# A change to a kernel

A Trainium2 kernel in raw Bass. Each change is traced through the code before it is run; then its result is given, and at the end why.

## The inputs

From the reference program:

~~~python
kernel_name = 'mk_recurrent_d1_jaxref_r4_1e742a'
~~~

The reference program's inputs, by name, type and shape:

~~~text
L0_attn_hidden_states: float32 [8, 512, 256]
L0_attn_Wq: float32 [256, 256]
L0_attn_bq: float32 [256]
L0_attn_Wk: float32 [256, 256]
L0_attn_bk: float32 [256]
L0_attn_Wv: float32 [256, 256]
L0_attn_bv: float32 [256]
L0_attn_dist_emb: float32 [511, 16]
L0_attn_Wo: float32 [256, 256]
L0_attn_bo: float32 [256]
L0_attn_ln_gamma: float32 [256]
L0_attn_ln_beta: float32 [256]
L0_ffn_g1: float32 [256]
L0_ffn_be1: float32 [256]
L0_ffn_mix_w: float32 [256, 256]
L0_ffn_mix_b: float32 [256]
L0_ffn_g2: float32 [256]
L0_ffn_be2: float32 [256]
L0_ffn_router_w: float32 [256, 8]
L0_ffn_w1: float32 [8, 256, 1024]
L0_ffn_b1: float32 [8, 1024]
L0_ffn_w2: float32 [8, 1024, 256]
L0_ffn_b2: float32 [8, 256]
~~~

## The kernel

This version passes the check below. Parts that the changes do not touch are left out, as marked.

~~~python
from contextlib import ExitStack
import concourse.bass as bass
from concourse import mybir
F32 = mybir.dt.float32
BF16 = mybir.dt.bfloat16
I32 = mybir.dt.int32
FR = mybir.dt.float32r
ALU = mybir.AluOpType
ACT = mybir.ActivationFunctionType
AX = mybir.AxisListType
P = 128
B, S, E = 8, 512, 256
H, D = 16, 16
M_POS = 256
NE, F = 8, 1024
TOPK = 2
BH = B * H
ST = S // P
NT = B * ST
KC = E // P
FC = F // P
PARTS = 3
TB = 128
TB_SHIFT = 7
NBLK = TOPK * B * S // TB + NE - 1
# ... lines 26 to 31 left out
KS = D * len(PAIRS)
WIN = 2 * S
LT = 4
TILE = S // LT
# ... lines 36 to 44 left out
CAP = B * S + TB
ROWS = NE * CAP + (NBLK - TOPK * B * S // TB) * TB
def after(eng, sem, value):
    if value > 0:
        eng.wait_ge(sem, value)
class Steps:
    def __init__(self, eng, sem, base, spare=None, at=0):
        self.eng, self.sem, self.base, self.n, self.spare, self.at = eng, sem, base, 0, spare, at
# ... lines 53 to 55 left out
    def settle(self):
        self.eng.wait_ge(self.sem, self.base + self.n + self.at)
    def settle_apart(self):
        self.settle()
        self.eng.memset(self.spare, 0.0)
def over_tiles(vec, n):
    return vec.unsqueeze(1).to_broadcast([P, n, E])
def root(nc, step, arg, a, y):
# ... lines 64 to 67 left out
    for _ in range(3):
        step.did(nc.vector.tensor_tensor(a, y, y, ALU.mult))
        step.settle()
        step.did(nc.vector.tensor_tensor(a, a, arg, ALU.mult))
        step.settle()
        step.did(nc.vector.tensor_scalar(a, a, -0.5, 1.5, ALU.mult, ALU.add))
        step.settle()
        step.did(nc.vector.tensor_tensor(y, y, a, ALU.mult))
# ... lines 76 to 82 stand in the diff
            return ctx.enter_context(nc.sbuf_tensor(name, shape, dt))
        def sem(name):
            return ctx.enter_context(nc.semaphore(name))
        ident, tabq, tabk = keep["ident"], keep["tabq"], keep["tabk"]
        xn, xnT, wvm, rms2 = keep["xn"], keep["xnT"], keep["wvm"], keep["rms2"]
        turned = [ctx.enter_context(nc.psum_tensor(f"turned{i}", [P, S], F32)) for i in range(2)]
        prod = [ctx.enter_context(nc.psum_tensor(f"qk_product{i}", [P, S], F32)) for i in range(4)]
        once = ctx.enter_context(nc.psum_tensor("once", [P, 2, E], F32))
        wq, wk, mix, wo = (sb(n, [P, KC, E]) for n in ("wq_sb", "wk_sb", "mix_sb", "wo_plain_sb"))
        cols = keep["cols"]
        rows = sb("rows_sb", [P, 2, E])
        spread = sb("spread", [P, 2, KC, P])
        cvec, bo = keep["cvec"], keep["bo"]
# ... lines 96 to 102 left out
        st, mv, work = sb("stats", [P, PAIR, 6]), sb("mv", [P, PAIR, 2]), sb("work", [P, 3, 2 * PAIR])
# ... lines 104 to 114 left out
        block = ctx.enter_context(nc.Block())
        @block.sync
        def _(sp):
            def load(b):
                sp.dma_start(xn[:, b * ST:(b + 1) * ST], t["x"][b * S:(b + 1) * S].rearrange("(p t) e -> p t e", t=ST)).then_inc(s_x[b], 16)
# ... lines 120 to 129 left out
            sp.dma_start(wvm[:, :, 0:E], t["Wv"].rearrange("(k p) n -> p k n", p=P)).then_inc(s_w, 16)
# ... lines 131 to 137 left out
            sp.dma_start(keep["tri"][:], t["tri"]).then_inc(s_ahead, 16)
            sp.dma_start(keep["rw"][:], t["router_w"].rearrange("(k p) n -> p k n", p=P)).then_inc(s_ahead, 16)
            sp.dma_start(keep["first_row"][:], t["first_row"].partition_broadcast(P)).then_inc(s_ahead, 16)
            sp.dma_start(keep["turn_no"][:], t["turn_no"].partition_broadcast(P)).then_inc(s_ahead, 16)
            def store_xn(b):
                sp.wait_ge(s_xn, b + 1)
                sp.dma_start(t["xn"][b * S:(b + 1) * S].rearrange("(p t) e -> p t e", t=ST), xn[:, b * ST:(b + 1) * ST]).then_inc(s_xs[b], 16)
            store_xn(0)
            store_xn(1)
            for b in range(B):
                for k, done in enumerate((s_p0, s_p1, s_p2)):
                    sp.wait_ge(done, 4 * (b + 1) if k == 0 else b + 1)
                    for c in range(4):
                        at = b * H + (c % 2) * (H // KC)
                        dst = t["parts"][k if c < 2 else 2 * PARTS - 1 - k, :, at:at + H // KC].rearrange("d h s -> h d s")
# ... lines 153 to 161 left out
        def _(pool):
# ... lines 163 to 170 left out
            for k in range(KC):
                step.did(nc.gpsimd.tensor_scalar(wvm[:, k, E:2 * E], mix[:, k], cols[:, 0, k:k + 1], None, ALU.mult))
# ... lines 173 to 177 left out
        def _(act):
# ... lines 179 to 181 left out
            def take_turned(b):
                for k in range(KC):
                    act.wait_ge(s_t, b * KC + k + 1)
                    nc.scalar.copy(xnT[:, b, k], turned[k][:]).then_inc(s_ta, 1)
# ... lines 186 to 191 left out
            def second_part(b):
                act.wait_ge(s_r, 4 * (b + 1))
                nc.scalar.copy(part[b % PRING][1][:], qk[b % 2][:]).then_inc(s_p1, 1)
# ... lines 195 to 206 left out
        def _(dve):
            step = Steps(dve, s_d, 0, spare[:], at=0)
            def statistics(p, half):
                own = xn[:, p * PAIR:(p + 1) * PAIR]
                dve.wait_ge(s_x[2 * p + half], 16)
                for i in range(half * ST, half * ST + ST):
                    step.did(nc.vector.bn_stats(st[:, i], own[:, i]))
            def roots():
                step.settle_apart()
                for i in range(PAIR):
                    step.did(nc.vector.bn_aggr(mv[:, i], st[:, i]))
                step.settle()
                arg, a, y = (work[:, i] for i in range(3))
# ... lines 220 to 225 left out
            def applied(p, half):
                own = xn[:, p * PAIR:(p + 1) * PAIR]
                y = work[:, 2]
                for i in range(half * ST, half * ST + ST):
                    step.did(nc.vector.tensor_scalar(own[:, i], own[:, i], mv[:, i, 0:1], y[:, i:i + 1], ALU.subtract, ALU.mult))
                step.settle()
                nc.vector.memset(spare[:], 0.0).then_inc(s_xn, 1)
            def second_scale(p):
                arg, a, y = (work[:, i] for i in range(3))
                step.did(nc.vector.tensor_tensor(a[:, 0:PAIR], arg[:, 0:PAIR], y[:, 0:PAIR], ALU.mult))
                step.settle()
                step.did(nc.vector.tensor_tensor(rms2[:, p * PAIR:(p + 1) * PAIR], a[:, 0:PAIR], y[:, PAIR:2 * PAIR], ALU.mult))
# ... lines 238 to 256 left out
            statistics(0, 0)
            statistics(0, 1)
            roots()
            applied(0, 0)
            applied(0, 1)
            second_scale(0)
            dve.wait_ge(s_wqk, 16 * 3)
            for p in range(B // 2):
                more = p + 1 < B // 2
                rest(2 * p, 0)
                if more:
                    statistics(p + 1, 0)
                rest(2 * p, 1)
                if more:
                    statistics(p + 1, 1)
# ... lines 272 to 280 left out
                if more:
                    applied(p + 1, 0)
                rest(2 * p + 1, 1)
                rest(2 * p + 1, 2)
                if more:
                    applied(p + 1, 1)
# ... lines 287 to 293 left out
        def _(pe):
            pe.wait_ge(s_id, 16)
            def turn(b):
                pe.wait_ge(s_xn, b + 1)
                after(pe, s_ta, b * KC)
                for k in range(KC):
                    for i in range(ST):
                        last = nc.tensor.transpose(turned[k][:, i * P:(i + 1) * P], xn[:, b * ST + i, k * P:(k + 1) * P], ident[:])
                    last.then_inc(s_t, 1)
            def product(b, c):
# ... lines 304 to 307 left out
                for k in range(KC):
                    last = nc.tensor.matmul(prod[c][:], w[:, k, (c % 2) * P:(c % 2 + 1) * P], xnT[:, b, k],
                                            start=(k == 0), stop=(k == KC - 1))
                last.then_inc(s_qk, 1)
            turn(0)
            pe.wait_ge(s_wqk, 16 * 3)
            for b in range(B):
                for c in range(3):
                    product(b, c)
                if b + 1 < B:
                    turn(b + 1)
                product(b, 3)
                if b == 0:
                    pe.wait_ge(s_w, 16 * 5)
                    pe.wait_ge(s_setup, 2 + KC)
                    for i, w in enumerate((mix, wo)):
                        for k in range(KC):
                            last = nc.tensor.matmul(once[:, i], spread[:, i, k], w[:, k], start=(k == 0), stop=(k == KC - 1))
                    last.then_inc(s_once, 1)
def route(nc, t, keep):
    with ExitStack() as ctx:
        def sb(name, shape, dt=F32):
            return ctx.enter_context(nc.sbuf_tensor(name, shape, dt))
        def sem(name):
            return ctx.enter_context(nc.semaphore(name))
        ident, cols = keep["ident"], keep["cols"]
        xn, xnT, wvm, rms2 = keep["xn"], keep["xnT"], keep["wvm"], keep["rms2"]
        y_slots, pair_w, owner, row_of, fresh = keep["slots"], keep["pair_w"], keep["owner"], keep["row_of"], keep["fresh"]
        slots = sb("row_slots", [P, TOPK, NT], I32)
        shift_f, y_slot_f = sb("shift_f", [P, NE]), sb("y_slot_f", [P, TOPK, NT])
        vm = [ctx.enter_context(nc.psum_tensor(f"v_mix{i}", [P, 2 * E], F32)) for i in range(4)]
        turned = [ctx.enter_context(nc.psum_tensor(f"z_turned{i}", [P, S], F32)) for i in range(2)]
        lg = ctx.enter_context(nc.psum_tensor("logits", [P, PAIR, NE], F32))
        cnt = ctx.enter_context(nc.psum_tensor("counts", [P, 2, NE], F32))
        cvec = keep["cvec"]
        tri, rw, first_row, turn_no = keep["tri"], keep["rw"], keep["first_row"], keep["turn_no"]
        ones = sb("ones", [P, P])
        va = [sb(f"va{i}", [P, ST, E]) for i in range(2)]
        z = [sb(f"z{i}", [P, PAIR, E]) for i in range(ZRING)]
        zT = sb("zT", [P, KC, S])
        st, mv, work = sb("stats2", [P, PAIR, 6]), sb("mv2", [P, PAIR, 2]), sb("work2", [P, 3, PAIR])
        pr, left, top = sb("probs8", [P, PAIR, NE]), sb("rest8", [P, PAIR, NE]), sb("top8", [P, PAIR, 8])
        m8 = sb("m8", [P, PAIR, 1])
        picked = sb("picked", [P, NE, PAIR])
        ranks, before = sb("ranks", [P, NE, PAIR]), sb("before", [P, NE, PAIR])
        inner = [sb(f"inner{i}", [P, NE, PAIR]) for i in range(2)]
        hits = [sb(f"hits{i}", [P, NE, PAIR]) for i in range(2)]
# ... lines 355 to 357 left out
        comb, place = sb("comb", [P, NT, NE]), sb("place", [P, NT, NE])
        first_of, both, slot_f = sb("first_of", [P, NT]), sb("both", [P, PAIR]), sb("slot_f", [P, 2, PAIR])
        all_of = sb("all_of", [P, NT])
        is_first, w_first = sb("is_first", [P, NT, NE]), sb("w_first", [P, NT, NE])
        whole_i, blocks, ends = sb("whole_i", [P, NE], I32), sb("blocks", [P, NE]), sb("ends", [P, NE])
        void_f, void = sb("void_f", [P, NE]), sb("void", [P, NE], I32)
# ... lines 364 to 366 left out
        blank = sb("blank", [P, E])
        by_head = [sb(f"by_head{i}", [KS, H, 2 * TILE], BF16) for i in range(2)]
        by_row = sb("by_row", [KS, 2 * TILE, BH], BF16)
        spare = sb("spare2", [P, 1])
        s_one, s_blank = sem("ones_set"), sem("blank_set")
        s_vm, s_va, s_x2 = sem("v_mix_product"), sem("v_taken"), sem("x2_ready")
# ... lines 373 to 389 stand in the diff
                if b >= 2:
# ... lines 391 to 408 stand in the diff
            def shifted(b):
                own = slice(b * ST, (b + 1) * ST)
                nc.gpsimd.tensor_tensor(xn[:, own], xn[:, own], over_tiles(cvec[:], ST), ALU.add).then_inc(s_xc, 1)
            def store_x1(b):
                pool.wait_ge(s_x2, (b + 1) * ST)
                pool.dma_start(t["x1"][b * S:(b + 1) * S].rearrange("(p t) e -> p t e", t=ST), xn[:, b * ST:(b + 1) * ST]).then_inc(s_x1, 16)
# ... lines 415 to 418 left out
            for p in range(B // 2):
                if 0 < p < 3:
                    store_x1(2 + 2 * p)
                    store_x1(3 + 2 * p)
                pool.wait_ge(s_slot, p + 1)
# ... lines 424 to 447 stand in the diff
                    if k == 0:
                        after(act, s_lg, b)
                    nc.scalar.activation(zT[:, k], turned[k][:], ACT.Identity, bias=cols[:, 3, k:k + 1],
                                         scale=cols[:, 2, k:k + 1]).then_inc(s_za, 1)
# ... lines 452 to 484 stand in the diff
        def _(dve):
            v = Steps(dve, s_d, 0, spare[:], at=0)
            def then(ins):
                v.did(ins)
                v.settle()
            def residual(b):
                for i in range(ST):
                    n = b * ST + i
                    dve.wait_ge(s_va, n + 1)
                    if i == 0:
# ... lines 495 to 501 stand in the diff
                    v.did(nc.vector.bn_stats(st[:, i], own[:, i]))
                v.settle_apart()
                for i in range(PAIR):
                    v.did(nc.vector.bn_aggr(mv[:, i], st[:, i]))
                v.settle()
# ... lines 507 to 513 stand in the diff
            def shift(p):
                dve.wait_ge(s_lg, 2 * (p + 1))
                then(nc.vector.tensor_reduce(m8[:], lg[:], AX.X, ALU.max))
                nc.vector.tensor_tensor(pr[:], lg[:], m8[:].to_broadcast([P, PAIR, NE]), ALU.subtract).then_inc(s_sh, 1)
            def choose(p):
                own = slice(p * PAIR, (p + 1) * PAIR)
# ... lines 520 to 522 left out
                v.did(nc.vector.tensor_tensor(pr[:], pr[:], m8[:].to_broadcast([P, PAIR, NE]), ALU.mult))
                v.settle_apart()
                for i in range(PAIR):
                    v.did(nc.vector.max(top[:, i], pr[:, i]))
                v.settle()
                v.did(nc.vector.memset(top[:, :, TOPK:8], -1.0))
                v.settle_apart()
                for i in range(PAIR):
# ... lines 531 to 534 left out
                v.did(nc.vector.tensor_tensor(comb[:, own], pr[:], hit[:].rearrange("p e t -> p t e"), ALU.mult))
                then(nc.vector.tensor_tensor_scan(ranks[:].rearrange("p e t -> p (e t)"), ones[:, 0:NE * PAIR],
# ... lines 537 to 539 left out
                nc.vector.tensor_tensor(here[p % 2][:], ranks[:, :, PAIR - 1], before[:, :, 0], ALU.subtract).then_inc(s_here, 1)
                then(nc.vector.tensor_tensor(inner[p % 2][:], before[:], before[:, :, 0:1].to_broadcast([P, NE, PAIR]), ALU.subtract))
            def place_pair(p):
                own = slice(p * PAIR, (p + 1) * PAIR)
# ... lines 544 to 550 left out
                at = place[:, own].rearrange("p t e -> p e t")
                then(nc.vector.tensor_tensor(at, inner[p % 2][:], base[:].unsqueeze(2).to_broadcast([P, NE, PAIR]), ALU.add))
                then(nc.vector.tensor_tensor(at, at, hits[p % 2][:], ALU.mult))
                then(nc.vector.tensor_reduce(first_of[:, own], place[:, own], AX.X, ALU.max))
                then(nc.vector.tensor_reduce(both[:], place[:, own], AX.X, ALU.add))
                v.did(nc.vector.tensor_scalar(slot_f[:, 0], first_of[:, own], -1.0, None, ALU.add))
                then(nc.vector.tensor_tensor(slot_f[:, 1], both[:], first_of[:, own], ALU.subtract))
                then(nc.vector.tensor_scalar(slot_f[:, 1], slot_f[:, 1], -1.0, None, ALU.add))
# ... lines 559 to 565 stand in the diff
                then(nc.vector.tensor_tensor(void_f[:], cnt[:, 1], first_row[:], ALU.add))
                then(nc.vector.tensor_scalar(void_f[:], void_f[:], -1.0, None, ALU.add))
                nc.vector.tensor_copy(void[:], void_f[:]).then_inc(s_void, 1)
                then(nc.vector.tensor_scalar(whole_i[:], whole_i[:], TB_SHIFT, None, ALU.logical_shift_right))
                then(nc.vector.tensor_copy(blocks[:], whole_i[:]))
                then(nc.vector.tensor_tensor_scan(ends[:], ones[:, 0:NE], blocks[:], 0.0, ALU.mult, ALU.add))
# ... lines 572 to 577 left out
                then(nc.vector.tensor_scalar(begun[:], begun[:], float(TB), None, ALU.mult))
                then(nc.vector.scalar_tensor_tensor(row_f[:], owner_f[:], float(CAP), begun[:], ALU.mult, ALU.add))
# ... lines 580 to 586 left out
                then(nc.vector.scalar_tensor_tensor(shift_f[:], shift_f[:], float(TB), first_row[:], ALU.mult, ALU.subtract))
                then(nc.vector.tensor_scalar(is_first[:], place[:], 0.0, None, ALU.is_gt))
                then(nc.vector.scalar_tensor_tensor(w_first[:], is_first[:], 1.0, shift_f[:].unsqueeze(1).to_broadcast([P, NT, NE]),
# ... lines 590 to 598 left out
                then(nc.vector.tensor_tensor(is_first[:], place[:], first_of[:].unsqueeze(2).to_broadcast([P, NT, NE]), ALU.is_equal))
                then(nc.vector.tensor_tensor(w_first[:], comb[:], is_first[:], ALU.mult))
                then(nc.vector.tensor_reduce(pair_w[:, 0], w_first[:], AX.X, ALU.add))
                then(nc.vector.tensor_tensor(w_first[:], comb[:], w_first[:], ALU.subtract))
                then(nc.vector.tensor_reduce(pair_w[:, 1], w_first[:], AX.X, ALU.add))
            nc.vector.memset(ones[:], 1.0).then_inc(s_one, 1)
# ... lines 605 to 655 stand in the diff
                for i in range(ST):
                    for k in range(KC):
# ... lines 658 to 663 stand in the diff
                after(pe, s_slot, p)
                last = nc.tensor.matmul(cnt[:, 0], tri[:], here[p % 2][:], start=True, stop=(p == 0))
                if p:
                    pe.wait_ge(s_tot, p)
# ... lines 668 to 688 stand in the diff
            pe.wait_ge(s_slot, B // 2)
            nc.tensor.matmul(cnt[:, 1], ones[:], total[:], start=True, stop=True).then_inc(s_cnt, 1)
def experts(nc, t, keep, sems):
    with ExitStack() as ctx:
        def sb(name, shape, dt=F32):
            return ctx.enter_context(nc.sbuf_tensor(name, shape, dt))
        def sem(name):
            return sems.enter_context(nc.semaphore(name))
        ident, owner, tabq, tabk = keep["ident"], keep["owner"], keep["tabq"], keep["tabk"]
        row_of, cols, fresh = keep["row_of"], keep["cols"], keep["fresh"]
        up = [ctx.enter_context(nc.psum_tensor(f"up{i}", [P, FC // 2, TB], F32)) for i in range(2)]
        dn = ctx.enter_context(nc.psum_tensor("dn", [P, E], F32))
        tp = ctx.enter_context(nc.psum_tensor("tp", [P, KC, TB], F32))
        rl = [ctx.enter_context(nc.psum_tensor(f"rl{i}", [P, 2, 512], F32)) for i in range(2)]
# ... lines 703 to 710 left out
        xT = [sb(f"rowsT{i}", [P, KC, TB]) for i in range(2)]
        hid = sb("hid", [P, FC, TB])
        qst = sb("qrows_sb", [KS, PIECES, PIECE, BH], BF16)
        kst = [sb(f"krows_sb{i}", [KS, PIECE, BH], BF16) for i in range(KRING)]
        by_head, both = keep["late_by_head"], keep["square"]
        by_row = both[0:KS].bitcast(BF16).rearrange("k a (c h) -> k (a c) h", h=BH)
# ... lines 717 to 729 left out
        s_br, s_bs = sem("late_by_row_ready"), sem("late_by_row_stored")
# ... lines 731 to 749 left out
        def rel_stored(eng):
            for i in range(SRING):
                eng.wait_ge(s_os[i], 16 * len(range(i, TILES * UNITS, SRING)))
        def y_stored(eng):
            for i in range(2):
                eng.wait_ge(s_ys[i], 16 * len(range(i, NBLK, 2)))
        def products_read(eng):
            eng.wait_ge(s_y, NBLK)
            eng.wait_ge(s_qa, TILES * UNITS)
        def sync(sp):
            def load_k(x):
                after(sp, s_kp, (x - KRING + 1) * PER_PIECE)
                tile, p = x // PIECES, x % PIECES
                for at, row, n in RUNS[1]:
                    src = t["stack"][tile % LT].rearrange("q d l h -> (q d) l h")[row:row + n, p * PIECE:(p + 1) * PIECE]
                    sp.dma_start(kst[x % KRING][at:at + n], src).then_inc(s_kl[x % KRING], 16)
            def load_q(lt, p):
                for at, row, n in RUNS[0]:
                    src = t["stack"][lt].rearrange("q d l h -> (q d) l h")[row:row + n, p * PIECE:(p + 1) * PIECE]
                    sp.dma_start(qst[at:at + n, p], src).then_inc(s_ql[p], 16)
            for b in range(B):
# ... lines 771 to 776 stand in the diff
                load_q(0, p)
            sp.wait_ge(s_br, B)
            for i in range(2):
                dst = t["stack"][2 + i].rearrange("q d l h -> (q d) l h")
                sp.dma_start(dst, by_row[:, i * TILE:(i + 1) * TILE]).then_inc(s_bs, 16)
            sp.wait_ge(s_bs, 16 * 2)
# ... lines 783 to 796 left out
        def gpsimd(pool):
            def load_rows(jb, slot):
                row = row_at(jb)
                pool.dma_start(xr[slot][:], t["sorted"][bass.ds(row, TB)]).then_inc(s_x[slot], 16)
            def load_first(jb, slot, e1):
                pool.dma_start(first[slot][:], t["w1"][bass.ds(e1, 1)].rearrange("o p f -> p (o f)"), cond=is_fresh(jb)).then_inc(s_w1[slot], 16)
            def load_second(jb, slot, e1):
                pool.dma_start(second[slot][:], t["w2"][bass.ds(e1, 1)].rearrange("o p f -> p (o f)"), cond=is_fresh(jb)).then_inc(s_w2[slot], 16)
            def is_fresh(jb):
                if jb < 2:
                    return None
                return pool.value_load(fresh[0:1, bass.ds(jb, 1)], min_val=0, max_val=1)
            def owner_of(jb):
                return pool.value_load(owner[0:1, bass.ds(jb, 1)], min_val=0, max_val=NE - 1)
            def row_at(jb):
                return pool.value_load(row_of[0:1, bass.ds(jb, 1)], min_val=0, max_val=ROWS - TB)
# ... lines 813 to 817 left out
            for jb in range(NBLK):
# ... lines 819 to 828 left out
                pool.dma_start(t["ysorted"][bass.ds(jb * TB, TB)], yo[slot][:]).then_inc(s_ys[slot], 16)
            y_stored(pool)
            rel_stored(pool)
        def scalar(act):
            def relative(jb, spot):
                for side, tile, u, r in due(jb, spot):
                    if side == 0:
                        act.wait_ge(s_kp, tile * UNITS + u + 1)
                        if tile == 0 and u == 0:
                            act.wait_ge(s_bs, 16 * 2)
# ... lines 839 to 844 left out
                        nc.scalar.copy(dst, src).then_inc(s_kc, 1)
# ... lines 846 to 857 left out
        def vector(dve):
# ... lines 859 to 872 left out
            def repack(b):
                dve.wait_ge(s_bh[b % 2], 16 * (b // 2 + 1))
                nc.vector.tensor_copy(by_row[:, :, b * H:(b + 1) * H], by_head[b % 2][:].rearrange("k h l -> k l h")).then_inc(s_br, 1)
            take_rows(0)
            for jb in range(NBLK):
                slot = jb % 2
                for b in range(sum(REPACKS[:jb]), sum(REPACKS[:jb + 1])):
                    repack(b)
# ... lines 881 to 890 left out
        def tensor(pe):
            def relative(jb, spot):
                for side, tile, u, r in due(jb, spot):
# ... lines 894 to 904 left out
                    for i in range(UN):
                        at = u * UN + i
                        dst = rl[r][:, i // 4, i % 4 * TILE:(i % 4 + 1) * TILE]
                        if side == 0:
                            lhs = kst[x % KRING][:, at % PIECE]
                            rhs = tabk[:, bass.ds((S - 1) - (rt * TILE + at) + lt * TILE, TILE)]
                        else:
                            lhs = qst[:, at // PIECE, at % PIECE]
                            rhs = tabq[:, bass.ds((S - 1) - (lt * TILE + at) + rt * TILE, TILE)]
                        last = nc.tensor.matmul(dst, lhs, rhs, start=True, stop=True)
                    last.then_inc((s_kp, s_qp)[side], 1)
            def turn_rows(jb):
# ... lines 917 to 919 left out
                for k in range(KC):
                    last = nc.tensor.transpose(tp[:, k], xr[slot][:, k * P:(k + 1) * P], ident[:])
                last.then_inc(s_tp, 1)
# ... lines 923 to 950 left out
def attention(nc, t, keep, sems, before):
    with ExitStack() as ctx:
        def sb(name, shape, dt=F32):
            return ctx.enter_context(nc.sbuf_tensor(name, shape, dt))
        def sem(name):
            return sems.enter_context(nc.semaphore(name))
        ident, slots, pair_w = keep["ident"], keep["slots"], keep["pair_w"]
        HG = 4
# ... lines 959 to 966 left out
        pt = [ctx.enter_context(nc.psum_tensor(f"pt{i}", [P, S], F32)) for i in range(2)]
        cx = [ctx.enter_context(nc.psum_tensor(f"cx{i}", [P, S], F32)) for i in range(2)]
        rows_ps = ctx.enter_context(nc.psum_tensor("recip_rows_ps", [P, S], F32))
        wo_ps = ctx.enter_context(nc.psum_tensor("wo_ps", [P, 2, E], F32))
# ... lines 971 to 993 left out
        st, mv, work = sb("att_stats", [P, ST, 6]), sb("att_mv", [P, ST, 2]), sb("att_work", [P, 3, ST])
# ... lines 995 to 1000 left out
        s_sc, s_su, s_e = sem("scores_done"), sem("scores_taken"), sem("exp_done")
# ... lines 1002 to 1012 left out
        def sync(sp):
# ... lines 1014 to 1041 left out
            for half in range(2):
                sp.wait_ge(s_fin, 2 * half + 2)
                dst = t["out"][(B - 1) * S:B * S].rearrange("(p t) e -> p t e", t=ST)
                sp.dma_start(dst[:, 2 * half:2 * half + 2], hh[:, 2 * half:2 * half + 2]).then_inc(s_end, 16)
            sp.wait_ge(s_end, 32)
        def gpsimd(pool):
# ... lines 1048 to 1061 left out
            def gather(b, half):
                for i in range(2):
                    for k in range(TOPK):
                        at = b * ST + half * 2 + i
                        pool.indirect_dma_start(yg[:, i, k], None, t["ysorted"],
                                                bass.IndirectOffsetOnAxis(slots[:, k, at:at + 1], 0),
                                                bounds_check=NBLK * TB - 1, oob_is_err=False).then_inc(s_yg, 16)
            step = Steps(pool, s_pl, 0, at=0)
            def add_experts(b, half):
                pool.wait_ge(s_yg, (b * ST + half * 2 + 2) * 32)
# ... lines 1072 to 1077 left out
                for k, done in enumerate((s_y1, s_yu)):
                    if k:
                        pool.wait_ge(s_y1, b * 2 + half + 1)
                    own = ax[b % 2][:, half * 2:half * 2 + 2]
                    nc.gpsimd.tensor_tensor(own, own, yg[:, :, k], ALU.add).then_inc(done, 1)
# ... lines 1083 to 1118 left out
            def reload(b):
                after(pool, s_hh, 2 * b)
                pool.dma_start(xo[:], t["xn"][b * S:(b + 1) * S].rearrange("(p t) e -> p t e", t=ST)).then_inc(s_xo, 16)
# ... lines 1122 to 1140 left out
        def scalar(act):
# ... lines 1142 to 1148 left out
            def take(n, r):
# ... lines 1150 to 1152 left out
                nc.scalar.copy(turned(n // HG, n % HG, r), pt[r % 2][:]).then_inc(s_pa, 1)
# ... lines 1154 to 1167 left out
        def vector(dve):
            nc.vector.memset(one_row[:], 1.0).then_inc(s_zero, 1)
            def score(n, i):
# ... lines 1171 to 1174 left out
                dve.wait_ge(s_sc, n * ST + i + 1)
# ... lines 1176 to 1201 left out
            def add_rest(b, half):
                dve.wait_ge(s_wo, b * 2 + half + 1)
# ... lines 1204 to 1206 left out
                nc.vector.tensor_tensor(hh[:, 2 * half:2 * half + 2], wo_ps[:], xo[:, 2 * half:2 * half + 2], ALU.add).then_inc(s_hh, 1)
            stat = Steps(dve, s_st, 0, at=0)
            def statistics(b, half):
                dve.wait_ge(s_hh, b * 2 + half + 1)
                for i in range(2 * half, 2 * half + 2):
                    stat.did(nc.vector.bn_stats(st[:, i], hh[:, i]))
                stat.settle()
                nc.vector.memset(spare[:, ST:ST + 1], 0.0)
                for i in range(2 * half, 2 * half + 2):
                    stat.did(nc.vector.bn_aggr(mv[:, i], st[:, i]))
                stat.settle()
            def seed(b):
                ve, a, y = (work[:, i] for i in range(3))
# ... lines 1220 to 1224 left out
            def finish_last():
                ve, a, y = (work[:, i] for i in range(3))
# ... lines 1227 to 1245 left out
            for n in range(HEADS):
                b, h, g, j = n // H, n % H, n // HG, n % HG
# ... lines 1248 to 1259 left out
                if b and h in adds:
                    add_rest(b - 1, adds.index(h))
                if b and h in stats:
                    statistics(b - 1, stats.index(h))
# ... lines 1264 to 1267 left out
            for half in range(2):
                add_rest(B - 1, half)
                statistics(B - 1, half)
            seed(B - 1)
            finish_last()
        def tensor(pe):
            before["products_read"](pe)
            def score(n, i):
# ... lines 1276 to 1279 left out
                nc.tensor.matmul(sc[i % 2][:], qs[g % 2][:, j].rearrange("k (p t) -> k t p", t=ST)[:, i], ks[g % 2][:, j], start=True,
                                 stop=True).then_inc(s_sc, 1)
            def turn(n, r):
                if r == 0:
                    pe.wait_ge(s_e, (n + 1) * ST)
                after(pe, (s_pa, s_pd)[r % 2], n * 2 + r // 2)
                for i in range(ST):
                    last = nc.tensor.transpose(pt[r % 2][:, i * P:(i + 1) * P], sm[n % HG][:, i, r * P:(r + 1) * P], ident[:])
                last.then_inc(s_pt, 1)
            def context(g, r):
# ... lines 1290 to 1296 left out
                for k in range(HG):
                    v = vs[o % 2][:, r, (g % 2 * HG + k) * 2 * D:(g % 2 * HG + k + 1) * 2 * D]
                    last = nc.tensor.matmul(cx[o % 2][32 * k:32 * (k + 1)], v, turned(g, k, r), start=(r == 0 and g % 2 == 0),
                                            stop=(r == ST - 1 and g % 2 == 1), skip_group_check=True)
                if r == ST - 1:
                    last.then_inc(s_cx, 1)
            def recip_rows(o):
                pe.wait_ge(s_er, o + 1)
                after(pe, s_rc, o)
                for i in range(ST):
                    last = nc.tensor.matmul(rows_ps[:, i * P:(i + 1) * P], ex[:, o % 2, i], ident[:],
                                            start=True, stop=True, skip_group_check=True)
                last.then_inc(s_bc, 1)
            def project(b, i, half):
                if half == 0:
# ... lines 1312 to 1317 left out
                for k in (half,):
                    last = nc.tensor.matmul(wo_ps[:, i % 2], cT[b % 2][:, k, i * P:(i + 1) * P], wo[:, k],
                                            start=(k == 0), stop=False, skip_group_check=True)
                if half:
                    last = nc.tensor.matmul(wo_ps[:, i % 2], one_row[:], bo[0:1], start=False, stop=True, skip_group_check=True)
                if half and i % 2:
                    last.then_inc(s_wo, 1)
# ... lines 1325 to 1327 left out
            for n in range(HEADS):
                b, h, g, j = n // H, n % H, n // HG, n % HG
                for i in range(ST):
                    if n + AHEAD < HEADS:
                        score(n + AHEAD, i)
                    turn(n, i)
# ... lines 1334 to 1342 left out
            for i in range(ST):
                for half in range(2):
                    project(B - 1, i, half)
        return dict(sync=sync, gpsimd=gpsimd, scalar=scalar, vector=vector, tensor=tensor)
def program(nc, t):
    with ExitStack() as ctx:
        def sb(name, shape, dt=F32):
            return ctx.enter_context(nc.sbuf_tensor(name, shape, dt))
        keep = {
            "ident": sb("ident", [P, P]),
            "cols": sb("cols_sb", [P, 5, KC]),
            "tabq": sb("tabq", [KS, WIN], BF16),
            "tabk": sb("tabk", [KS, WIN], BF16),
# ... lines 1356 to 1361 stand in the diff
            blocks = dict(keep, owner=owner, fresh=fresh, row_of=row_of)
            with nc.sbuf_tensor("xn_all", [P, NT, E], F32) as xn, nc.sbuf_tensor("xnT_all", [P, B, KC, S], F32) as xnT, \
                    nc.sbuf_tensor("wv_mix", [P, KC, 2 * E], F32) as wvm, nc.sbuf_tensor("rms2", [P, NT], F32) as rms2, \
                    nc.sbuf_tensor("tri_sb", [P, P], F32) as tri, nc.sbuf_tensor("router_sb", [P, KC, NE], F32) as rw, \
                    nc.sbuf_tensor("first_row", [P, NE], F32) as first_row, nc.sbuf_tensor("turn_no", [P, NBLK], F32) as turn_no, \
                    nc.sbuf_tensor("cvec", [P, E], F32) as cvec:
                early = dict(blocks, xn=xn, xnT=xnT, wvm=wvm, rms2=rms2, tri=tri, rw=rw, first_row=first_row, turn_no=turn_no, cvec=cvec)
                project(nc, t, early)
                route(nc, t, early)
            with nc.sbuf_tensor("late_by_head0", [KS, H, 2 * TILE], BF16) as late0, nc.sbuf_tensor("late_by_head1", [KS, H, 2 * TILE], BF16) as late1, \
                    nc.sbuf_tensor("square", [P, TILE, TILE], F32) as both, ExitStack() as sems:
# ... lines 1373 to 1375 left out
                block = sems.enter_context(nc.Block())
# ... lines 1377 to 1396 left out
def kernel(**inputs):
# ... lines 1398 to 1404 left out
    row = dist + M_POS - 1
    row = np.where(row < 0, row + emb.shape[0], row)
    row = np.clip(row, 0, emb.shape[0] - 1)
    tabq = emb[row].T
# ... lines 1409 to 1412 left out
    arrays = {
# ... lines 1414 to 1426 left out
        "first_row": (np.arange(NE) * CAP + 1).astype(np.float32), "Wo": a["L0_attn_Wo"],
# ... lines 1428 to 1436 left out
    for name, shape, dt in (("parts", (2 * PARTS, D, BH, S), BF16), ("stack", (LT, 2 * PARTS, D, TILE, BH), BF16),
                            ("xn", (B * S, E), F32), ("va", (B * S, E), F32), ("x1", (B * S, E), F32),
                            ("sorted", (ROWS, E), F32), ("ysorted", (NBLK * TB, E), F32),
# ... lines 1440 to 1445 left out
~~~

## The check

Each version is built for the chip and then run in the instruction-level simulator with its race detector on. The run must end, and the outputs must be finite and agree with the reference within bounds. A version can fail by a data race, a semaphore race, a deadlock, NaN or inf, wrong values, a read of memory that it has not written, or a refusal by the build. The simulator fills memory that was never written with NaN and refuses most reads of bytes that still belong to an earlier tile.

## Change 1, to the kernel above

~~~diff
--- before.py
+++ after.py
@@ -76,7 +76,8 @@
         step.settle()
 PAIR = 2 * ST
 PRING = 3
-ZRING = 2
+ZRING = 3
+BY_ACT, BY_DVE = (0, 1, 2, 3, 5, 7), (4, 6)
 def project(nc, t, keep):
     with ExitStack() as ctx:
         def sb(name, shape, dt=F32):
@@ -373,17 +374,20 @@
         s_d, s_z, s_tz, s_za = sem("route_steps"), sem("z_ready"), sem("z_turned"), sem("zT_ready")
         s_lg, s_sh, s_ex = sem("logits_ready"), sem("logits_shifted"), sem("exp8_done")
         s_here, s_cnt, s_tot, s_slot = sem("hits_counted"), sem("counts_ready"), sem("total_ready"), sem("slots_ready")
-        s_xc = sem("xn_shifted")
-        s_void, s_fill, s_sc = sem("void_ready"), sem("void_filled"), sem("rows_scattered")
+        s_xc, s_clear = sem("xn_shifted"), sem("void_cleared")
+        s_void, s_fill, s_sc = sem("void_ready"), sem("idle_filled"), [sem(f"rows_scattered{i}") for i in range(B // 2)]
         s_vs = [sem(f"va_stored{i}") for i in range(2)]
         s_x1 = sem("x1_stored")
         s_bh = [sem(f"by_head_loaded{i}") for i in range(2)]
-        s_ba, s_bd, s_bs = sem("by_row_by_act"), sem("by_row_by_dve"), sem("by_row_stored")
+        s_ba, s_bd, s_bs = sem("by_row_by_act"), sem("by_row_by_dve"), keep["stack_stored"]
         block = ctx.enter_context(nc.Block())
         def repack_done(eng, b):
-            eng.wait_ge((s_ba, s_bd)[b % 2], b // 2 + 1)
-        def repacked(b):
-            return by_row[:, :, b * H:(b + 1) * H], by_head[b % 2][:].rearrange("k h l -> k l h")
+            if b in BY_ACT:
+                eng.wait_ge(s_ba, 2 * BY_ACT.index(b) + 2)
+            else:
+                eng.wait_ge(s_bd, BY_DVE.index(b) + 1)
+        def repacked(b, h, n):
+            return by_row[:, :, b * H + h:b * H + h + n], by_head[b % 2][:, h:h + n].rearrange("k h l -> k l h")
         @block.sync
         def _(sp):
             for b in range(B):
@@ -391,18 +395,20 @@
                     repack_done(sp, b - 2)
                 src = t["parts"].rearrange("q d h s -> (q d) h s")[:, b * H:(b + 1) * H, 0:2 * TILE]
                 sp.dma_start(by_head[b % 2][:], src).then_inc(s_bh[b % 2], 16)
+            sp.wait_ge(s_void, 1)
+            for e in range(NE):
+                row = sp.value_load(void[0:1, e:e + 1], min_val=0, max_val=NE * CAP - TB)
+                for i in range(TB // P):
+                    sp.dma_start(t["sorted"][bass.ds(row + i * P, P)], blank[:]).then_inc(s_clear, 16)
             for b in range(B - 2, B):
                 repack_done(sp, b)
             for i in range(2):
                 dst = t["stack"][i].rearrange("q d l h -> (q d) l h")
                 sp.dma_start(dst, by_row[:, i * TILE:(i + 1) * TILE]).then_inc(s_bs, 16)
-            sp.wait_ge(s_bs, 16 * 2)
+            sp.wait_ge(s_clear, 16 * NE * (TB // P))
         @block.gpsimd
         def _(pool):
             nc.gpsimd.memset(blank[:], 0.0).then_inc(s_blank, 1)
-            def clear(row):
-                for i in range(TB // P):
-                    pool.dma_start(t["sorted"][bass.ds(row + i * P, P)], blank[:]).then_inc(s_fill, 16)
             pool.wait_ge(s_blank, 1)
             idle = t["sorted"][NE * CAP:ROWS].rearrange("(n p) e -> p n e", p=P)
             pool.dma_start(idle, blank[:].unsqueeze(1).to_broadcast([P, (ROWS - NE * CAP) // P, E])).then_inc(s_fill, 16)
@@ -424,24 +430,24 @@
                 for i in range(p * PAIR, (p + 1) * PAIR):
                     for k in range(TOPK):
                         pool.indirect_dma_start(t["sorted"], bass.IndirectOffsetOnAxis(slots[:, k, i:i + 1], 0),
-                                                z[p % ZRING][:, i % PAIR], None, bounds_check=NE * CAP - 1, oob_is_err=False).then_inc(s_sc, 16)
-            pool.wait_ge(s_void, 1)
-            for e in range(NE):
-                row = pool.value_load(void[0:1, e:e + 1], min_val=0, max_val=NE * CAP - TB)
-                clear(row)
+                                                z[p % ZRING][:, i % PAIR], None, bounds_check=NE * CAP - 1, oob_is_err=False).then_inc(s_sc[p], 16)
             pool.wait_ge(s_x1, 16 * B)
-            pool.wait_ge(s_sc, 16 * TOPK * NT)
-            pool.wait_ge(s_fill, 16 * (NE * (TB // P) + 1))
+            for p in range(B // 2):
+                pool.wait_ge(s_sc[p], 16 * TOPK * PAIR)
+            pool.wait_ge(s_fill, 16)
         @block.scalar
         def _(act):
-            def take_v(b):
+            def take_v(b, i):
+                act.wait_ge(s_vm, b * ST + i + 1)
+                if i == 0:
+                    after(act, s_vs[b % 2], 16 * (b // 2))
+                nc.scalar.copy(va[b % 2][:, i], vm[i][:, 0:E]).then_inc(s_va, 1)
+                if i == ST - 1:
+                    act.wait_ge(s_va, (b + 1) * ST)
+                    act.dma_start(t["va"][b * S:(b + 1) * S].rearrange("(p t) e -> p t e", t=ST), va[b % 2][:]).then_inc(s_vs[b % 2], 16)
+            def take_all(b):
                 for i in range(ST):
-                    act.wait_ge(s_vm, b * ST + i + 1)
-                    if i == 0:
-                        after(act, s_vs[b % 2], 16 * (b // 2))
-                    nc.scalar.copy(va[b % 2][:, i], vm[i][:, 0:E]).then_inc(s_va, 1)
-                act.wait_ge(s_va, (b + 1) * ST)
-                act.dma_start(t["va"][b * S:(b + 1) * S].rearrange("(p t) e -> p t e", t=ST), va[b % 2][:]).then_inc(s_vs[b % 2], 16)
+                    take_v(b, i)
             def take_turned(b):
                 for k in range(KC):
                     act.wait_ge(s_tz, b * KC + k + 1)
@@ -452,33 +458,52 @@
             def exponents(p):
                 act.wait_ge(s_sh, p + 1)
                 nc.scalar.activation(pr[:], pr[:], ACT.Exp).then_inc(s_ex, 1)
-            def repack(b):
+            def repack(b, half):
                 act.wait_ge(s_bh[b % 2], 16 * (b // 2 + 1))
-                nc.scalar.copy(*repacked(b)).then_inc(s_ba, 1)
-            take_v(0)
-            take_v(1)
-            repack(0)
-            take_v(2)
-            take_v(3)
+                nc.scalar.copy(*repacked(b, half * (H // 2), H // 2)).then_inc(s_ba, 1)
+            take_all(0)
+            repack(0, 0)
+            take_all(1)
+            repack(0, 1)
+            take_all(2)
+            repack(1, 0)
+            take_all(3)
+            repack(1, 1)
             take_turned(0)
+            take_v(4, 0)
+            take_v(4, 1)
             take_turned(1)
-            repack(2)
-            take_v(4)
+            take_v(4, 2)
+            take_v(4, 3)
+            take_v(5, 0)
+            take_v(5, 1)
             exponents(0)
+            take_v(5, 2)
+            take_v(5, 3)
+            repack(2, 0)
             take_turned(2)
+            take_v(6, 0)
+            take_v(6, 1)
             take_turned(3)
-            take_v(5)
-            take_v(6)
-            repack(4)
+            take_v(6, 2)
+            take_v(6, 3)
+            take_v(7, 0)
+            take_v(7, 1)
             exponents(1)
+            take_v(7, 2)
+            take_v(7, 3)
+            repack(2, 1)
             take_turned(4)
             take_turned(5)
-            take_v(7)
-            repack(6)
+            repack(3, 0)
             exponents(2)
             take_turned(6)
             take_turned(7)
             exponents(3)
+            repack(3, 1)
+            for b in BY_ACT[4:]:
+                for half in range(2):
+                    repack(b, half)
             for i in range(2):
                 act.wait_ge(s_vs[i], 16 * B // 2)
         @block.vector
@@ -495,7 +520,7 @@
                         dve.wait_ge(s_xc, b + 1)
                     nc.vector.scalar_tensor_tensor(xn[:, n], vm[i][:, E:2 * E], rms2[:, n:n + 1], xn[:, n],
                                                    ALU.mult, ALU.add).then_inc(s_x2, 1)
-            def normalized(p):
+            def statistics(p):
                 own = xn[:, p * PAIR:(p + 1) * PAIR]
                 dve.wait_ge(s_x2, (p + 1) * PAIR)
                 for i in range(PAIR):
@@ -507,7 +532,10 @@
                 arg, a, y = (work[:, i] for i in range(3))
                 then(nc.vector.tensor_scalar(arg, mv[:, :, 1], EPS_LN, None, ALU.add))
                 root(nc, v, arg, a, y)
-                after(dve, s_sc, 16 * TOPK * PAIR * (p - ZRING + 1))
+            def applied(p):
+                own, y = xn[:, p * PAIR:(p + 1) * PAIR], work[:, 2]
+                if p >= ZRING:
+                    dve.wait_ge(s_sc[p - ZRING], 16 * TOPK * PAIR)
                 for i in range(PAIR):
                     nc.vector.tensor_scalar(z[p % ZRING][:, i], own[:, i], mv[:, i, 0:1], y[:, i:i + 1],
                                             ALU.subtract, ALU.mult).then_inc(s_z, 1)
@@ -559,7 +587,7 @@
                 nc.vector.tensor_copy(slots[:, :, own], slot_f[:]).then_inc(s_slot, 1)
             def repack(b):
                 dve.wait_ge(s_bh[b % 2], 16 * (b // 2 + 1))
-                nc.vector.tensor_copy(*repacked(b)).then_inc(s_bd, 1)
+                nc.vector.tensor_copy(*repacked(b, 0, H)).then_inc(s_bd, 1)
             def finish():
                 dve.wait_ge(s_cnt, B // 2 + 1)
                 then(nc.vector.tensor_scalar(whole_i[:], cnt[:, 1], float(TB - 1), None, ALU.add))
@@ -605,51 +633,54 @@
             dve.wait_ge(s_one, 1)
             residual(0)
             residual(1)
-            normalized(0)
+            statistics(0)
             residual(2)
+            applied(0)
             residual(3)
-            normalized(1)
-            repack(1)
+            statistics(1)
+            residual(4)
+            applied(1)
             shift(0)
             choose(0)
-            residual(4)
+            residual(5)
             place_pair(0)
-            residual(5)
-            normalized(2)
-            repack(3)
+            statistics(2)
+            residual(6)
+            applied(2)
             shift(1)
             choose(1)
-            residual(6)
+            residual(7)
             place_pair(1)
-            residual(7)
-            normalized(3)
-            repack(5)
+            statistics(3)
+            applied(3)
             shift(2)
             choose(2)
             place_pair(2)
-            repack(7)
             shift(3)
             choose(3)
             place_pair(3)
+            repack(BY_DVE[0])
             finish()
+            for b in BY_DVE[1:]:
+                repack(b)
         @block.tensor
         def _(pe):
-            def v_and_mix(b):
-                for i in range(ST):
-                    n = b * ST + i
-                    after(pe, s_va, n - ST + 1)
-                    after(pe, s_x2, n - ST + 1)
-                    for k in range(KC):
-                        last = nc.tensor.matmul(vm[i][:], xnT[:, b, k, i * P:(i + 1) * P], wvm[:, k],
-                                                start=(k == 0), stop=(k == KC - 1))
-                    last.then_inc(s_vm, 1)
-            def logits(b):
+            def v_and_mix(b, i):
+                n = b * ST + i
+                after(pe, s_va, n - ST + 1)
+                after(pe, s_x2, n - ST + 1)
+                for k in range(KC):
+                    last = nc.tensor.matmul(vm[i][:], xnT[:, b, k, i * P:(i + 1) * P], wvm[:, k],
+                                            start=(k == 0), stop=(k == KC - 1))
+                last.then_inc(s_vm, 1)
+            def turn(b):
                 pe.wait_ge(s_z, (b + 1) * ST)
                 after(pe, s_za, b * KC)
                 for k in range(KC):
                     for i in range(ST):
                         last = nc.tensor.transpose(turned[k][:, i * P:(i + 1) * P], z[b // 2 % ZRING][:, b % 2 * ST + i, k * P:(k + 1) * P], ident[:])
                     last.then_inc(s_tz, 1)
+            def logits(b):
                 pe.wait_ge(s_za, (b + 1) * KC)
                 if b % 2 == 0:
                     after(pe, s_sh, b // 2)
@@ -658,6 +689,12 @@
                         last = nc.tensor.matmul(lg[:, b % 2 * ST + i], zT[:, k, i * P:(i + 1) * P], rw[:, k],
                                                 start=(k == 0), stop=(k == KC - 1))
                 last.then_inc(s_lg, 1)
+            def pair_beside(p, b):
+                for half in range(2):
+                    turn(2 * p + half)
+                    for i in range(2 * half, 2 * half + 2):
+                        v_and_mix(b, i)
+                    logits(2 * p + half)
             def counts(p):
                 pe.wait_ge(s_one, 1)
                 pe.wait_ge(s_here, p + 1)
@@ -668,21 +705,19 @@
                     last = nc.tensor.matmul(cnt[:, 0], ones[:], total[:], start=False, stop=True)
                 last.then_inc(s_cnt, 1)
             for b in range(4):
-                v_and_mix(b)
-            logits(0)
-            logits(1)
-            v_and_mix(4)
-            logits(2)
-            logits(3)
+                for i in range(ST):
+                    v_and_mix(b, i)
+            pair_beside(0, 4)
+            for i in range(ST):
+                v_and_mix(5, i)
             counts(0)
-            v_and_mix(5)
-            v_and_mix(6)
-            logits(4)
-            logits(5)
+            pair_beside(1, 6)
+            for i in range(ST):
+                v_and_mix(7, i)
             counts(1)
-            v_and_mix(7)
-            logits(6)
-            logits(7)
+            for b in range(4, B):
+                turn(b)
+                logits(b)
             counts(2)
             counts(3)
             pe.wait_ge(s_tot, B // 2)
@@ -771,6 +806,7 @@
                 after(sp, s_br, b - 1)
                 src = t["parts"].rearrange("q d h s -> (q d) h s")[:, b * H:(b + 1) * H, 2 * TILE:4 * TILE]
                 sp.dma_start(by_head[b % 2][:], src).then_inc(s_bh[b % 2], 16)
+            sp.wait_ge(keep["stack_stored"], 16 * 2)
             for x in range(KRING):
                 load_k(x)
             for p in range(PIECES):
@@ -1356,6 +1392,7 @@
             "slots": sb("slots", [P, TOPK, NT], I32),
             "pair_w": sb("pair_w", [P, TOPK, NT]),
             "bo": sb("bo_all", [P, E]),
+            "stack_stored": ctx.enter_context(nc.semaphore("stack_stored")),
         }
         with nc.sbuf_tensor("owner", [P, NBLK], I32) as owner, nc.sbuf_tensor("fresh", [P, NBLK], I32) as fresh, \
                 nc.sbuf_tensor("row_of", [P, NBLK], I32) as row_of:
~~~

### Trace

1. Hunks in order.
- Constants: ZRING 2→3 (a third `z`), BY_ACT and BY_DVE.
- Semaphores: new `s_clear`; `s_sc` becomes four; `s_bs` becomes `keep["stack_stored"]`. `repack_done` and `repacked` are rewritten, with half copies over heads.
- SP: takes over the clearing of void rows; its end wait on `s_bs` becomes one on `s_clear`.
- Pool: loses the clearing; waits on four `s_sc` and on `s_fill` 16.
- ACT: `take_v` per i, repack by halves, new order.
- DVE: `normalized` is split into `statistics` and `applied`; new order; repacks of 4 and 6 only.
- PE: `v_and_mix(b, i)`, `turn` apart from `logits`, `pair_beside`.
- Experts SP: a wait on `stack_stored` 32 before `load_k`. Program: that semaphore is created.

2. Space. Does the third `z` fit? It adds 8*256*4 = 8192 B. Outside route: 512+40+2048+2048+256+256+1024, plus three of 71*4 = 852, gives 7036. `early`: 32768+32768+4096+128+512+64+32+284+1024 = 71676, total 78712. Route's printed tensors: about 46500 up to `blank`, then `by_head` 16384, `by_row` 65536, `spare` 4, so 128420. Sum 207132 against about 208 KiB. About 5.7 KB remains for lines 355-357 and 364-366, which are left out; vectors of 71 and 8 columns fit there. The total cannot be closed, but nothing printed exceeds it.

3. Repack counts. ACT's order is 0,0; 0,1; 1,0; 1,1; 2,0; 2,1; 3,0; 3,1; then 5 and 7 by halves. BY_ACT.index gives thresholds 2, 4, 6, 8, 10, 12 for b=0,1,2,3,5,7, the exact running counts. DVE: b=4 gives 1, b=6 gives 2. SP's load 4 waits `s_ba` 6, load 5 waits 8, load 6 waits `s_bd` 1, load 7 waits `s_ba` 10. Each buffer is emptied before its reload. The final waits for b=6 (`s_bd` 2) and b=7 (`s_ba` 12) cover every column of `by_row`, since each engine's counts rise in order. Halves write columns b*16+h to +8: shapes [96,256,8] on both sides.

4. Can these waits lock? DVE `repack(4)` needs load 4, which needs ACT's repack(2,1), placed after exponents(1) and not dependent on `place_pair(3)`. `repack(6)` needs load 6, released by `repack(4)` earlier on DVE. SP reaches `wait_ge(s_void, 1)` after load 7, which needs repack(5), last on ACT but dependent only on load 5. No cycle.

5. PE, ACT, DVE first trips. PE does n=0..15, each after `s_va` and `s_x2` of n-3. DVE: residual 0, 1, statistics(0), residual(2), applied(0) (`s_z` 8), residual(3). PE turn(0) needs `s_z` 4; v(4,0) needs `s_x2` 13, from residual(3); logits(0) needs `s_za` 2. ACT's order take_turned(0), v(4,0), v(4,1), take_turned(1), v(4,2), v(4,3) matches. take_turned(1) waits `s_lg` 1, and logits(0) precedes turn(1).
DVE then needs `s_va` 20 for residual(4), all taken before exponents(0); shift(0) needs `s_lg` 2. choose(0) needs exponents(0), which ACT reaches after v(5,1); PE's v(5,0), v(5,1) need `s_x2` 17, 18 from residual(4). No cycle.

6. Middle and last trips. counts(0) needs `s_here` 1 from choose(0). turn(2) needs `s_z` 12, from applied(1), before shift(0). v(6,*) needs `s_x2` 21..24 from residual(5). ACT takes v(7,0), v(7,1) before exponents(1); these need residual(6), which precedes shift(1). place_pair(1) needs counts(1), after v(7,3), whose `s_x2` 28 is from residual(6). Then turn(4) has `s_z` 20 from applied(2); turn(6) needs 28 from applied(3), before shift(2), and logits(6) needs `s_sh` 3, from shift(2), which waits only `s_lg` 6. counts(2) follows logits(7), which needs take_turned(7) after exponents(2). All advance.

7. Ring of z. applied(3) overwrites z[0] after `s_sc[0]` 256 = 16*2*8, the full count of pair 0's scatters. The Trainium skill's DMA page says only the full count means the data has landed, and that a shared in-flight semaphore can fill early; the split avoids that. PE's turn(0), turn(1) reads ended before `s_lg` 2, which shift(0) awaited. Pool reaches pair 0's scatter on `s_slot` 1, well before applied(3), so no lock.

8. Split of `normalized`. Could `mv` or `work` be overwritten before use? statistics(1) comes after applied(0), statistics(2) after applied(1), and likewise for 3. `root` closes with `step.settle()`, so y is settled. residual(2) and residual(4) touch only their own `xn` tiles.

9. PSUM. vm 4, turned 2, lg 1, cnt 1 make 8 banks. vm[i] is rewritten after both `s_va` and `s_x2` of n-4; DVE reads only after ACT's `s_va`. turned waits `s_za` (b)*KC; lg waits `s_sh`; zT is guarded by `after(act, s_lg, b)`. Ordered.

10. Clearing on SP. `blank` is written by Pool, and SP never waits `s_blank`. Pool waits `s_blank` before its later `shifted`, whose `s_xc` DVE waits; DVE's `s_void` reaches SP, so the chain is closed. `void` is written by the instruction that raises `s_void`. Rows: e*CAP+count to +128. Scatters go below count, so they are disjoint though unordered with pairs 1..3; the idle fill starts at NE*CAP. For e=7 the row is at most NE*CAP-128, in bounds. A plain DMA at a register address is no SWDGE-only feature. `s_clear` ends at 8*16 = 128, as awaited.

11. `by_row` outlives its scope: the store's end is no longer awaited in route. Which expert tensors overlay it? In route it starts near 78712+62900 = 141.6 KB plus hidden bytes. In experts, from 7036: two late tiles 16384 and `square` 65536 reach 88956, so the early `by_head` loads and repacks lie below. Weights of 32768 B, if in lines 703-710, with rows, `xT` 2048 and `hid` 4096, end near 132 KB. Then `qst` 32768 and `kst` overlay it, and both are filled by SP after `wait_ge(keep["stack_stored"], 16 * 2)`. Relative products and their staging follow from those loads. Where the output tile `yo` lies is left out; if above `kst`, its first write could be unordered.

12. `stack_stored` lives in program scope, with 32 increments from two stores and one wait for 32. The stack reads of tiles 0 and 1 are on SP after that wait. The other route semaphores still get full end waits.

13. Weighing: no lock, count error or unwritten read appears. The riskiest access is the late read of `by_row`, closed for the visible overlays by the wait on `stack_stored` before `load_k`; the remaining risk is a race with an expert tile whose place is unseen. The likely forecast is a pass.

Verdict before the run: it passes the check (chance of passing: 68 in 100).

### Result

The version passed the check. It also gave the right result on a Trainium2 chip.

## Why change 1 passed

A near version failed with a semaphore race:

~~~text
SemaphoreRace: DVE (I-1898) waits for semaphore $157 rows_scattered >= 256, which can be met by Pool (I-1109) (incremented it to 16), Pool (I-1112) (incremented it to 32), Pool (I-1115) (incremented it to 48), Pool (I-1118) (incremented it to 64), Pool (I-1121) (incremented it to 80), Pool (I-1124) (incremented it to 96), Pool (I-1127) (incremented it to 112), Pool (I-1130) (incremented it to 128), Pool (I-1133) (incremented it to 144), Pool (I-1136) (incremented it to 160), Pool (I-1139) (incremented it to 176), Pool (I-1142) (incremented it to 192), Pool (I-1145) (incremented it to 208), Pool (I-1148) (incremented it to 224), Pool (I-1151) (incremented it to 240), Pool (I-1154) (incremente [cut]
~~~

From that version to this one (the hunks that bear on the fault; 4 others are left out):

~~~diff
--- before.py
+++ after.py
@@ -375,6 +375,6 @@
         s_lg, s_sh, s_ex = sem("logits_ready"), sem("logits_shifted"), sem("exp8_done")
         s_here, s_cnt, s_tot, s_slot = sem("hits_counted"), sem("counts_ready"), sem("total_ready"), sem("slots_ready")
-        s_xc = sem("xn_shifted")
-        s_void, s_fill, s_sc = sem("void_ready"), sem("void_filled"), sem("rows_scattered")
+        s_xc, s_clear = sem("xn_shifted"), sem("void_cleared")
+        s_void, s_fill, s_sc = sem("void_ready"), sem("idle_filled"), [sem(f"rows_scattered{i}") for i in range(B // 2)]
         s_vs = [sem(f"va_stored{i}") for i in range(2)]
         s_x1 = sem("x1_stored")
@@ -431,7 +431,9 @@
                     for k in range(TOPK):
                         pool.indirect_dma_start(t["sorted"], bass.IndirectOffsetOnAxis(slots[:, k, i:i + 1], 0),
-                                                z[p % ZRING][:, i % PAIR], None, bounds_check=NE * CAP - 1, oob_is_err=False).then_inc(s_sc, 16)
+                                                z[p % ZRING][:, i % PAIR], None, bounds_check=NE * CAP - 1, oob_is_err=False).then_inc(s_sc[p], 16)
             pool.wait_ge(s_x1, 16 * B)
-            pool.wait_ge(s_sc, 16 * TOPK * NT)
+            for p in range(B // 2):
+                pool.wait_ge(s_sc[p], 16 * TOPK * PAIR)
+            pool.wait_ge(s_fill, 16)
         @block.scalar
         def _(act):
@@ -533,5 +535,6 @@
             def applied(p):
                 own, y = xn[:, p * PAIR:(p + 1) * PAIR], work[:, 2]
-                after(dve, s_sc, 16 * TOPK * PAIR * (p - ZRING + 1))
+                if p >= ZRING:
+                    dve.wait_ge(s_sc[p - ZRING], 16 * TOPK * PAIR)
                 for i in range(PAIR):
                     nc.vector.tensor_scalar(z[p % ZRING][:, i], own[:, i], mv[:, i, 0:1], y[:, i:i + 1],
~~~

The easiest place to break is the reuse of `z[0]`. With `ZRING = 3`, `applied(3)` overwrites the tile that pair 0's 16 scatters read. It stands after `place_pair(1)` in the DVE order, so `s_slot` is already 2 and Pool may have pair 1's scatters in flight.

The near version waited there on one shared `s_sc` for 16*2*8*(3-3+1) = 256. Pair 1's increments can fill that count before pair 0 is finished. The message reports this wait, `rows_scattered >= 256`. Its list is cut inside the sixteenth entry, the last of pair 0's increments, so the other contributor is not printed. It can only be pair 1, because pair 2's scatters wait for `place_pair(2)`, which stands after `applied(3)`.

The rule comes from the message and from the Trainium skill's DMA page: completions of several DMAs in flight on one semaphore can mix, and only a full count tells that data has landed. Here `.then_inc(s_sc[p], 16)` and `dve.wait_ge(s_sc[p - ZRING], 16 * TOPK * PAIR)` give each pair its own semaphore, so 256 is exactly pair 0's total.

The kernel before the change used a shared `s_sc` safely. With `ZRING = 2`, `normalized(2)` waited for 256 before `place_pair(1)`, and `normalized(3)` for 512 before `place_pair(2)`, so no later scatter was issued yet.

The trace in hindsight. Step 7 decided it, by the right cause. Step 4 has one false phrase: "repack(5), last on ACT but dependent only on load 5". Both halves of `repack(7)` and the `s_vs` waits follow it, and it also queues behind `exponents(3)` and `repack(3, 1)`. No cycle results, since `exponents(3)` does not need `finish()`.

The sums 7036, 71676, 207132 and the thresholds 2 to 12 recount correctly.

Step 10 rests on calls of `shifted` that are left out. Step 11 guesses the layout of left-out expert tiles. Step 2 left the hidden bytes open. The result settles that the build found space and that the detector saw no race over `blank` or `by_row` in its run.

To carry over. When a change deepens a buffer ring, check at each slot-reuse wait which later DMAs may already have been issued on the same semaphore; if a later group can be in flight and its increments are not ordered after those of the earlier group, the running total no longer identifies the earlier group.
